# A change to a kernel

A Trainium2 kernel in Tile for eight cores. Each change is traced through the code before it is run; then its result is given, and at the end why.

## The kernel

This version passes the check below.

~~~python
import concourse.bass as bass
from concourse import mybir
from concourse.libnrt import PhysicalAddress, get_dma_mask_from_physical, logical_to_physical_core_id
from concourse.masks import make_identity
BF = mybir.dt.bfloat16
F32 = mybir.dt.float32
OP = mybir.AluOpType
ACTF = mybir.ActivationFunctionType
AX = mybir.AxisListType.X
ENG = mybir.EngineType
NCH = 4
PIX = 16
C = 48
def input_shard_spec():
    return {"x": (("core_a", "core_b"), "hbm", None, None)}
def _phys(arm, r):
    base = arm.logical - arm.logical % 8
    return logical_to_physical_core_id(base + r, arm.node_id_4, trn_type="TRN2")
def fl(ap):
    return ap.rearrange("p a b -> p (a b)")
class K:
    pass
def prep_loads(tc, k, ins):
    nc = tc.nc
    p = k.const
    k.wqkv_bf = p.tile([49, 144], BF, name="wqkv_bf")
    k.w1_bf = p.tile([49, 192], BF, name="w1_bf")
    k.gb = p.tile([49, 4], BF, name="gb")
    k.wpb = p.tile([128, 2, C], BF, name="wpb")
    k.b2 = p.tile([128, 2, C], BF, name="b2")
    k.w2a = p.tile([128, C], BF, name="w2a")
    k.w2b = p.tile([128, 2, C], BF, name="w2b")
    k.brev = p.tile([128, 8, 24], BF, name="brev")
    k.bias = p.tile([128, 3, 64], BF, name="bias")
    v = nc.vector
    v.memset(k.gb[:], 1.0)
    v.memset(k.wpb[:], 0.0)
    v.memset(k.b2[:], 0.0)
    v.memset(k.w2b[:], 0.0)
    q1, q2 = nc.scalar, nc.gpsimd
    row = lambda ap: ap.unsqueeze(0)
    col = lambda ap: ap.unsqueeze(1)
    q1.dma_start(out=k.wqkv_bf[0:48, :], in_=ins["L0_conv_qkv_w"][:, :])
    q1.dma_start(out=k.wqkv_bf[48:49, :], in_=row(ins["L0_conv_qkv_b"][:]))
    q2.dma_start(out=k.gb[0:48, 0:1], in_=col(ins["L0_conv_norm1_g"][:]))
    q2.dma_start(out=k.gb[0:48, 1:2], in_=col(ins["L0_conv_norm1_b"][:]))
    tab = ins["L0_conv_rel_bias_table"]
    for par in range(2):
        for mi in range(8):
            src = bass.AP(tab[:, :].tensor, tab[:, :].offset + mi * 3, [[45, 8], [45, 8], [1, 24]])
            (q1 if mi % 2 else nc.sync).dma_start(out=k.brev[par * 64 + mi * 8:par * 64 + mi * 8 + 8, :, :], in_=src)
    q2.dma_start(out=k.gb[0:48, 2:3], in_=col(ins["L0_conv_norm2_g"][:]))
    q2.dma_start(out=k.gb[0:48, 3:4], in_=col(ins["L0_conv_norm2_b"][:]))
    q2.dma_start(out=k.w1_bf[0:48, :], in_=ins["L0_conv_fc1_w"][:, :])
    q2.dma_start(out=k.w1_bf[48:49, :], in_=row(ins["L0_conv_fc1_b"][:]))
    for h in range(2):
        b = 64 * h
        q1.dma_start(out=k.wpb[b:b + 48, h, :], in_=ins["L0_conv_proj_w"][:, :])
        q1.dma_start(out=k.wpb[b + 48:b + 49, h, :], in_=row(ins["L0_conv_proj_b"][:]))
        q2.dma_start(out=k.b2[b + 48:b + 49, h, :], in_=row(ins["L0_conv_fc2_b"][:]))
        q2.dma_start(out=k.w2b[b:b + 64, h, :], in_=ins["L0_conv_fc2_w"][128:192, :])
    q2.dma_start(out=k.w2a[:, :], in_=ins["L0_conv_fc2_w"][0:128, :])
def prep_compute(tc, k):
    nc = tc.nc
    p, v, g, t = k.const, nc.vector, nc.gpsimd, nc.tensor
    k.idf = p.tile([64, 64], F32, name="idf")
    make_identity(nc, k.idf[:])
    k.idb = p.tile([128, 128], BF, name="idb")
    make_identity(nc, k.idb[:])
    k.jj = p.tile([128, 2, 64], BF, name="jj")
    g.memset(k.jj[:], 0.0)
    for par in range(2):
        a = k.jj[64 * par:64 * par + 64, :, :]
        g.affine_select(out=a, in_=a, compare_op=OP.not_equal, fill=1.0, base=-63,
                        pattern=[[0, 2], [1, 64]], channel_multiplier=1)
    k.mhalf = p.tile([128, PIX], F32, name="mhalf")
    v.memset(k.mhalf[:], -0.5)
    G = p.tile([49, 2, 2, 64], F32, name="G")
    v.memset(G[:], 0.0)
    for n in range(2):
        for h in range(2):
            v.tensor_scalar(out=G[:, n, h, 0:49], in0=k.idf[0:49, 0:49], scalar1=k.gb[:, 2 * n:2 * n + 1], scalar2=None, op0=OP.mult)
            v.tensor_copy(out=G[0:48, n, h, 48:49], in_=k.gb[0:48, 2 * n + 1:2 * n + 2])
    wqkv = p.tile([49, 144], F32, name="wqkv")
    v.tensor_copy(out=wqkv[:], in_=k.wqkv_bf[:])
    ps = k.psm.tile([128, 512], F32, name="pm")
    t.matmul(ps[:, 0:144], lhsT=fl(G[:, 0, :, :]), rhs=wqkv[:], start=True, stop=True)
    k.wvb = p.tile([128, 2, C], BF, name="wvb")
    v.memset(k.wvb[:], 0.0)
    for h in range(2):
        v.tensor_copy(out=k.wvb[64 * h:64 * h + 64, h, :], in_=ps[64 * h:64 * h + 64, 96:144])
    wqk = p.tile([64, 96], F32, name="wqk")
    v.tensor_copy(out=wqk[:], in_=ps[0:64, 0:96])
    ps2 = k.psm.tile([128, 512], F32, name="pm")
    for i in range(6):
        t.transpose(ps2[0:16, 64 * i:64 * i + 64], wqk[:, 16 * i:16 * i + 16], k.idf[:])
    wT = p.tile([16, 2, 3, 2, 64], F32, name="wT")
    for d in range(2):
        v.tensor_copy(out=wT[:, :, :, d, :], in_=ps2[0:16, 0:384].rearrange("p (a h c) -> p a h c", a=2, h=3))
    ps3 = k.psm.tile([128, 512], F32, name="pm")
    for h in range(3):
        t.matmul(ps3[:, 64 * h:64 * h + 64], lhsT=fl(wT[:, 0, h, :, :]), rhs=wT[:, 1, h, 0, :], start=True, stop=True)
    k.AB = p.tile([128, 3, 2, 64], BF, name="AB")
    v.memset(k.AB[:], 0.0)
    for h in range(2):
        v.tensor_scalar(out=k.AB[64 * h:64 * h + 64, :, h, :], in0=ps3[64 * h:64 * h + 64, 0:192].rearrange("p (h c) -> p h c", h=3),
                        scalar1=0.25, scalar2=None, op0=OP.mult)
    v.tensor_copy(out=k.bias[:].rearrange("p h (i j) -> p i j h", i=8), in_=k.brev[:].rearrange("p i (j h) -> p i j h", j=8))
    k.G = G
def prep_mlp(tc, k):
    nc = tc.nc
    p, v, t = k.const, nc.vector, nc.tensor
    w1 = p.tile([49, 192], F32, name="w1")
    v.tensor_copy(out=w1[:], in_=k.w1_bf[:])
    ps = k.psm.tile([128, 512], F32, name="pm")
    t.matmul(ps[:, 0:192], lhsT=fl(k.G[:, 1, :, :]), rhs=w1[:], start=True, stop=True)
    k.w1q = p.tile([128, 2, 128], BF, name="w1q")
    k.w1b = p.tile([128, 2, 64], BF, name="w1b")
    v.memset(k.w1q[:], 0.0)
    v.memset(k.w1b[:], 0.0)
    for h in range(2):
        s = slice(64 * h, 64 * h + 64)
        v.tensor_copy(out=k.w1q[s, h, :], in_=ps[s, 0:128])
        v.tensor_copy(out=k.w1b[s, h, :], in_=ps[s, 128:192])
    rs = p.tile([128, 2], F32, name="rs")
    v.tensor_reduce(out=rs[:], in_=k.wpb[:], op=OP.add, axis=AX)
    v.tensor_scalar(out=rs[:], in0=rs[:], scalar1=1.0 / C, scalar2=None, op0=OP.mult)
    k.wpc = p.tile([128, 2, C], BF, name="wpc")
    v.tensor_tensor(out=k.wpc[:], in0=k.wpb[:], in1=rs[:].unsqueeze(2).broadcast_to([128, 2, C]), op=OP.subtract)
    k.wpf = p.tile([128, 2, C], BF, name="wpf")
    v.tensor_tensor(out=k.wpf[:], in0=k.wpb[:], in1=k.b2[:], op=OP.add)
def ln1(tc, k, c, eng):
    nc = tc.nc
    v, g, w = nc.vector, nc.gpsimd, k.work
    px = slice(PIX * c, PIX * c + PIX)
    xs, xc = k.xs[:, px, :], k.xc[:, px, :]
    s1 = w.tile([128, PIX], F32, name="s1")
    v.tensor_reduce(out=s1[:], in_=xs, op=OP.add, axis=AX)
    v.tensor_scalar(out=s1[:], in0=s1[:], scalar1=1.0 / C, scalar2=None, op0=OP.mult)
    bc = lambda a: a[:].unsqueeze(2).broadcast_to([128, PIX, C])
    eng.tensor_tensor(out=xc, in0=xs, in1=bc(s1), op=OP.subtract)
    sq = w.tile([128, PIX, C], BF, name="sq")
    eng.tensor_tensor(out=sq[:], in0=xc, in1=xc, op=OP.mult)
    ss = w.tile([128, PIX], F32, name="ss")
    v.tensor_reduce(out=ss[:], in_=sq[:], op=OP.add, axis=AX)
    v.tensor_scalar(out=ss[:], in0=ss[:], scalar1=1.0 / C, scalar2=1e-5, op0=OP.mult, op1=OP.add)
    rstd = w.tile([128, PIX], F32, name="rstd")
    g.tensor_tensor(out=rstd[:], in0=ss[:], in1=k.mhalf[:], op=OP.pow)
    eng.tensor_tensor(out=k.xn[:, c].rearrange("p j a e -> p a j e")[:, :, :, 0:C], in0=xc.rearrange("p (a j) e -> p a j e", a=2),
                      in1=rstd[:].rearrange("p (a j) -> p a j", a=2).unsqueeze(3).broadcast_to([128, 2, 8, C]), op=OP.mult)
def attn(tc, k, c, ycopy):
    nc = tc.nc
    v, a, t, w = nc.vector, nc.scalar, nc.tensor, k.work
    pT = k.psm.tile([128, 8, 128], BF, name="pb")
    for j in range(8):
        t.transpose(pT[:, j, :], fl(k.xn[:, c, j]), k.idb[:])
    xT = w.tile([128, 8, 2, 8, 8], BF, name="xT")
    pTv = pT[:].rearrange("p j (s w i) -> p s w j i", s=2, w=8)
    for sd in range(2):
        v.tensor_copy(out=xT[:, :, sd], in_=pTv[:, sd])
    xTw = xT[:].rearrange("p w s j i -> p w (s j i)")
    y = w.tile([128, 3, 8, 2, 64], BF, name="y")
    n = 0
    for jh in range(2):
        for h in range(3):
            py = k.psm.tile([128, 512], F32, name="pm")
            t.matmul(py[:], lhsT=fl(k.AB[:, h, :, :]), rhs=xTw[:, 4 * jh:4 * jh + 4, :], start=True, stop=True)
            o = y[:, h, 4 * jh:4 * jh + 4].rearrange("p a b c -> p (a b c)")
            if ycopy[n]:
                a.copy(out=o, in_=py[:])
            else:
                v.tensor_copy(out=o, in_=py[:])
            n += 1
    vt = k.vt[c % 2]
    for hf in range(2):
        pv = k.psm.tile([128, 512], F32, name="pm")
        for w4 in range(4):
            t.matmul(pv[:, 96 * w4:96 * w4 + 96], lhsT=xTw[:, 4 * hf + w4, :], rhs=k.wvb[:], start=True, stop=True)
        v.tensor_copy(out=vt[:, 8 * hf:8 * hf + 8, :, 0:16], in_=pv[:, 0:384].rearrange("p (a h d) -> p a h d", a=8, h=3))
    PT = w.tile([128, 2, 8, 3, 64], BF, name="PT")
    for gr in range(4):
        S = k.pss.tile([128, 2, 512], F32, name="S")
        for par in range(2):
            r = slice(64 * par, 64 * par + 64)
            t.matmul(S[:, par, 0:384], lhsT=fl(k.jj[r, :, :]),
                     rhs=k.bias[r].rearrange("p h n -> p (h n)").unsqueeze(1).broadcast_to([64, 2, 192]), start=True, stop=False)
        for wi in range(2):
            for s in range(2):
                for par in range(2):
                    r = slice(64 * par, 64 * par + 64)
                    wr = 2 * gr + wi
                    t.matmul(S[64 * s:64 * s + 64, par, 192 * wi:192 * wi + 192], lhsT=xTw[r, wr, 64 * s:64 * s + 64],
                             rhs=y[r, :, wr, s, :].rearrange("p h (j i) -> p h i j", j=8),
                             start=False, stop=(wi == 1))
        a.activation(out=PT[:, :, 2 * gr:2 * gr + 2].rearrange("p a w h n -> p a (w h n)"), in_=S[:, :, 0:384], func=ACTF.Exp)
    o = k.ot[c % 2]
    for s in range(2):
        O = k.psm.tile([128, 512], F32, name="pm")
        r = slice(64 * s, 64 * s + 64)
        for w4 in range(4):
            for par in range(2):
                for h in range(3):
                    for wp in range(2):
                        wr = 2 * w4 + wp
                        b = (w4 * 2 + par) * 51 + h * 17
                        t.matmul(O[64 * wp:64 * wp + 64, b:b + 17], lhsT=PT[r, par, wr, h, :], rhs=vt[r, 2 * wr + par, h, :],
                                 start=True, stop=True)
        Ov = O[:, 0:408].rearrange("p (a h d) -> p a h d", a=8, h=3)
        rl = k.rl[:, c, s]
        v.reciprocal(out=rl, in_=Ov[:, :, :, 16])
        v.tensor_tensor(out=o[:, s].rearrange("p a b e -> p (a b) e")[:, :, 0:48].rearrange("p a (h d) -> p a h d", h=3),
                        in0=Ov[:, :, :, 0:16], in1=rl.unsqueeze(3).broadcast_to([128, 8, 3, 16]), op=OP.mult)
    pO = k.psm.tile([128, 8, 128], BF, name="pb")
    for s in range(2):
        for w4 in range(4):
            t.transpose(pO[:, 4 * s + w4, :], o[:, s, w4].rearrange("p a e -> p (a e)"), k.idb[:])
    OT = k.keep.tile([128, 8, 128], BF, name="OT")
    v.tensor_copy(out=OT[:], in_=pO[:])
    return fl(OT[:]).rearrange("p (t j) -> p j t", j=8)
def mlp(tc, k, c, OTv):
    nc = tc.nc
    v, a, t, w, g = nc.vector, nc.scalar, nc.tensor, k.work, nc.gpsimd
    xcv = k.xc[:].rearrange("p (w j) e -> p w j e", j=8)
    xsv = k.xs[:].rearrange("p (w j) e -> p w j e", j=8)
    rsv = k.res[:].rearrange("p (w j) e -> p w j e", j=8)
    x2n = k.x2n[c % 2]
    pT = k.psm.tile([128, 8, 128], BF, name="pb")
    x2T = w.tile([128, 8, 128], BF, name="x2T")
    G1 = w.tile([128, 2, 2, 512], BF, name="G1")
    G2 = w.tile([128, 2, 512], BF, name="G2")
    H2 = None
    for jh in range(2):
        js = slice(4 * jh, 4 * jh + 4)
        X = k.psm.tile([128, 2, 4, 64], F32, name="pm")
        Xf = X[:].rearrange("p a b e -> p (a b e)")[:, 0:384].rearrange("p (a b e) -> p a b e", a=2, b=4)
        t.matmul(Xf, lhsT=k.idb[:], rhs=xcv[:, 2 * c:2 * c + 2, js, :], start=True, stop=False)
        for j in range(4):
            t.matmul(Xf[:, :, j, :], lhsT=OTv[:, 4 * jh + j], rhs=k.wpc[:], start=False, stop=(j == 3))
        sq = w.tile([128, 2, 4, C], BF, name="sq2")
        a.activation(out=sq[:], in_=Xf, func=ACTF.Square)
        ss = w.tile([128, 2, 4], F32, name="ss2")
        v.tensor_reduce(out=ss[:], in_=sq[:], op=OP.add, axis=AX)
        v.tensor_scalar(out=ss[:], in0=ss[:], scalar1=1.0 / C, scalar2=1e-5, op0=OP.mult, op1=OP.add)
        rstd = w.tile([128, 2, 4], F32, name="rstd2")
        g.tensor_tensor(out=rstd[:], in0=ss[:], in1=k.mhalf[:, 0:8].rearrange("p (a b) -> p a b", a=2), op=OP.pow)
        v.tensor_tensor(out=x2n[:, js, :, 0:C].rearrange("p j a e -> p a j e"), in0=Xf,
                        in1=rstd[:].unsqueeze(3).broadcast_to([128, 2, 4, C]), op=OP.mult)
        for j in range(4):
            t.transpose(pT[:, 4 * jh + j, :], x2n[:, 4 * jh + j].rearrange("p a e -> p (a e)"), k.idb[:])
        v.tensor_copy(out=x2T[:, js, :], in_=pT[:, js, :])
        H1 = k.pss.tile([128, 2, 512], F32, name="S")
        for q in range(2):
            t.matmul(H1[:, q, :], lhsT=k.w1q[:, q, :], rhs=x2T[:, js, :], start=True, stop=True)
        a.activation(out=G1[:, jh], in_=H1[:], func=ACTF.Gelu)
    H2 = k.pss.tile([128, 2, 512], F32, name="S")
    for jh in range(2):
        t.matmul(H2[:, jh, :], lhsT=fl(k.w1b[:]), rhs=x2T[:, 4 * jh:4 * jh + 4, :], start=True, stop=True)
    a.activation(out=G2[:], in_=H2[:], func=ACTF.Gelu)
    for jh in range(2):
        js = slice(4 * jh, 4 * jh + 4)
        Y = k.psm.tile([128, 512], F32, name="pm")
        Yf = Y[:, 0:384].rearrange("p (a b e) -> p a b e", a=2, b=4)
        t.matmul(Yf, lhsT=k.idb[:], rhs=xsv[:, 2 * c:2 * c + 2, js, :], start=True, stop=False)
        for j in range(4):
            t.matmul(Yf[:, :, j, :], lhsT=OTv[:, 4 * jh + j], rhs=k.wpf[:], start=False, stop=False)
            ts = slice(128 * j, 128 * j + 128)
            for q in range(2):
                t.matmul(Yf[:, q, j, :], lhsT=G1[:, jh, q, ts], rhs=k.w2a[:], start=False, stop=False)
            t.matmul(Yf[:, :, j, :], lhsT=G2[:, jh, ts], rhs=k.w2b[:], start=False, stop=(j == 3))
        v.tensor_copy(out=rsv[:, 2 * c:2 * c + 2, js, :], in_=Yf)
def ship(tc, k, cc, c, out):
    nc = tc.nc
    px = slice(PIX * c, PIX * c + PIX)
    of = out.rearrange("b (q h) w c -> (b q) h w c", q=2)
    for arm in tc.SwitchCoreId([ENG.Pool, ENG.SP], n=256):
        rank = arm.logical % 8
        dst = _phys(arm, 0)
        pa = PhysicalAddress.from_phys(dst)
        if rank != 0:
            mask = get_dma_mask_from_physical(arm.pa.phys, dst)
            cc.remote_dma(out_ap=k.every[:, rank - 1, px, :].rearrange("p a b -> p (a b)"), in_ap=k.res[:, px, :].rearrange("p a b -> p (a b)"),
                          remote_sem=cc.sems[c], pid=pa.pnc, routing_id=pa.rid, dma_engine_mask=mask)
        else:
            if c == 0:
                cc.wait_entry_barrier(synchronizes=[k.every[:]])
            tot = sum(bin(get_dma_mask_from_physical(_phys(arm, s), dst)).count("1") for s in range(1, 8))
            cc.wait_inc(cc.sems[c], tot, acquire=[k.every[:, :, px, :]])
            for sd in range(2):
                h = slice(64 * sd, 64 * sd + 64)
                wx = slice(64 * sd + PIX * c, 64 * sd + PIX * c + PIX)
                nc.sync.dma_start(out=of[0][:, wx, :], in_=k.res[h, px, :])
                for r in range(1, 8):
                    nc.sync.dma_start(out=of[r][:, wx, :], in_=k.every[h, r - 1, px, :])
def kernel(tc, ins, outs):
    nc = tc.nc
    k = K()
    x = ins["x"]
    with tc.sbuf_pool(name="const", bufs=1) as k.const, tc.sbuf_pool(name="work", bufs=2) as k.work, \
            tc.sbuf_pool(name="keep", bufs=4) as k.keep, \
            tc.psum_pool(name="pss", bufs=2) as k.pss, tc.psum_pool(name="psm", bufs=2) as k.psm:
        p = k.const
        k.xs = p.tile([128, 64, C], BF, name="xs")
        k.xc = p.tile([128, 64, C], BF, name="xc")
        k.xn = p.tile([128, NCH, 8, 2, 64], BF, name="xn")
        k.res = p.tile([128, 64, C], BF, name="res")
        k.every = p.tile([128, 7, 64, C], BF, name="every")
        k.rl = p.tile([128, NCH, 2, 8, 3], F32, name="rl")
        k.vt = [p.tile([128, 16, 3, 17], BF, name="vt%d" % i) for i in range(2)]
        k.ot = [p.tile([128, 2, 4, 2, 64], BF, name="ot%d" % i) for i in range(2)]
        k.x2n = [p.tile([128, 8, 2, 64], BF, name="x2n%d" % i) for i in range(2)]
        for c in range(NCH):
            px = slice(PIX * c, PIX * c + PIX)
            for sd in range(2):
                nc.sync.dma_start(out=k.xs[64 * sd:64 * sd + 64, px, :], in_=x[0, :, 64 * sd + PIX * c:64 * sd + PIX * c + PIX, :])
        with tc.collective(replica_groups=[list(range(8))], shared_outs=[k.every[:]], sems=NCH) as cc:
            prep_loads(tc, k, ins)
            nc.vector.memset(k.xn[:].rearrange("p c j a e -> p (c j a) e")[:, :, 48:64], 1.0)
            for i in range(2):
                nc.vector.memset(k.vt[i][:, :, :, 16:17], 1.0)
                nc.vector.memset(k.ot[i][:, :, :, :, 48:64], 1.0)
                nc.vector.memset(k.x2n[i][:, :, :, 48:64], 1.0)
            prep_compute(tc, k)
            ln1(tc, k, 0, nc.vector)
            for c in range(1, NCH):
                ln1(tc, k, c, nc.gpsimd)
            OT = {}
            for half in range(2):
                for c in (2 * half, 2 * half + 1):
                    OT[c] = attn(tc, k, c, [0, 1, 0, 1, 0, 1])
                if half == 0:
                    prep_mlp(tc, k)
                for c in (2 * half, 2 * half + 1):
                    mlp(tc, k, c, OT[c])
                    ship(tc, k, cc, c, outs[0])
~~~

## The check

Each version is built for the chip and then run in the instruction-level simulator with its race detector on. The run must end, and the outputs must be finite and agree with the reference within bounds. A version can fail by a data race, a semaphore race, a deadlock, NaN or inf, wrong values, a read of memory that it has not written, or a refusal by the build. The simulator fills memory that was never written with NaN and refuses most reads of bytes that still belong to an earlier tile. Tile gives a tile its slot at its first write; tiles of one tag take their slots in the order in which the code first writes them, while other ready work may be reordered; a deadlock over slots is found when the kernel is built. The race detector takes semaphore waits and drains, with what follows from them, as order. Queue order serves between TensorE's matmuls and transposes, except in the row-tile case below; on another engine it does not order a compute instruction's write after an earlier compute instruction's read, whatever the distance. It also counts as data races, when nothing orders them, two engines on one PSUM bank and 32-partition quadrant, reads included; two matmuls from different row tiles of one tiling mode into one bank and quadrant; and two Pool instructions in which different Q7 cores both read or both write the same 16 partitions, the cores being counted from each operand's start partition. A wait on an engine's compute instruction covers its earlier compute instructions. Most reads of SBUF or PSUM bytes last written under another tensor's name are refused, padding included.

## Change 1, to the kernel above

~~~diff
--- before.py
+++ after.py
@@ -22,136 +22,162 @@
     pass
 def prep_loads(tc, k, ins):
     nc = tc.nc
-    p = k.const
+    p, g = k.const, nc.gpsimd
     k.wqkv_bf = p.tile([49, 144], BF, name="wqkv_bf")
     k.w1_bf = p.tile([49, 192], BF, name="w1_bf")
     k.gb = p.tile([49, 4], BF, name="gb")
-    k.wpb = p.tile([128, 2, C], BF, name="wpb")
-    k.b2 = p.tile([128, 2, C], BF, name="b2")
+    k.wp1 = p.tile([49, C], BF, name="wp1")
+    k.b2r = p.tile([49, C], BF, name="b2r")
     k.w2a = p.tile([128, C], BF, name="w2a")
-    k.w2b = p.tile([128, 2, C], BF, name="w2b")
-    k.brev = p.tile([128, 8, 24], BF, name="brev")
-    k.bias = p.tile([128, 3, 64], BF, name="bias")
-    v = nc.vector
-    v.memset(k.gb[:], 1.0)
-    v.memset(k.wpb[:], 0.0)
-    v.memset(k.b2[:], 0.0)
-    v.memset(k.w2b[:], 0.0)
-    q1, q2 = nc.scalar, nc.gpsimd
+    k.w2r = p.tile([64, C], BF, name="w2r")
+    k.brev = p.tile([64, 8, 45], BF, name="brev")
+    g.memset(k.b2r[:], 0.0)
+    q = nc.sync
     row = lambda ap: ap.unsqueeze(0)
     col = lambda ap: ap.unsqueeze(1)
-    q1.dma_start(out=k.wqkv_bf[0:48, :], in_=ins["L0_conv_qkv_w"][:, :])
-    q1.dma_start(out=k.wqkv_bf[48:49, :], in_=row(ins["L0_conv_qkv_b"][:]))
-    q2.dma_start(out=k.gb[0:48, 0:1], in_=col(ins["L0_conv_norm1_g"][:]))
-    q2.dma_start(out=k.gb[0:48, 1:2], in_=col(ins["L0_conv_norm1_b"][:]))
-    tab = ins["L0_conv_rel_bias_table"]
-    for par in range(2):
-        for mi in range(8):
-            src = bass.AP(tab[:, :].tensor, tab[:, :].offset + mi * 3, [[45, 8], [45, 8], [1, 24]])
-            (q1 if mi % 2 else nc.sync).dma_start(out=k.brev[par * 64 + mi * 8:par * 64 + mi * 8 + 8, :, :], in_=src)
-    q2.dma_start(out=k.gb[0:48, 2:3], in_=col(ins["L0_conv_norm2_g"][:]))
-    q2.dma_start(out=k.gb[0:48, 3:4], in_=col(ins["L0_conv_norm2_b"][:]))
-    q2.dma_start(out=k.w1_bf[0:48, :], in_=ins["L0_conv_fc1_w"][:, :])
-    q2.dma_start(out=k.w1_bf[48:49, :], in_=row(ins["L0_conv_fc1_b"][:]))
-    for h in range(2):
-        b = 64 * h
-        q1.dma_start(out=k.wpb[b:b + 48, h, :], in_=ins["L0_conv_proj_w"][:, :])
-        q1.dma_start(out=k.wpb[b + 48:b + 49, h, :], in_=row(ins["L0_conv_proj_b"][:]))
-        q2.dma_start(out=k.b2[b + 48:b + 49, h, :], in_=row(ins["L0_conv_fc2_b"][:]))
-        q2.dma_start(out=k.w2b[b:b + 64, h, :], in_=ins["L0_conv_fc2_w"][128:192, :])
-    q2.dma_start(out=k.w2a[:, :], in_=ins["L0_conv_fc2_w"][0:128, :])
+    x = ins["x"]
+    xv = x.rearrange("b h (s w) c -> s (b h) (w c)", s=2)
+    n0 = PIX * C
+    q.dma_start(out=k.xs[:, 0:PIX, :], in_=xv[:, :, 0:n0])
+    a2 = nc.scalar
+    a2.dma_start(out=k.wqkv_bf[0:48, :], in_=ins["L0_conv_qkv_w"][:, :])
+    q.dma_start(out=k.gb[0:48, 0:1], in_=col(ins["L0_conv_norm1_g"][:]))
+    a2.dma_start(out=k.gb[0:48, 1:2], in_=col(ins["L0_conv_norm1_b"][:]))
+    q.dma_start(out=k.wqkv_bf[48:49, :], in_=row(ins["L0_conv_qkv_b"][:]))
+    tab = ins["L0_conv_rel_bias_table"][:, :]
+    w = 7 * 45 + 24
+    src = bass.AP(tab.tensor, tab.offset, [[3, 8], [45, 8], [1, w]])
+    q.dma_start(out=k.brev[:].rearrange("p a b -> p (a b)")[:, 0:w], in_=src)
+    q.dma_start(out=k.xs[:, PIX:2 * PIX, :], in_=xv[:, :, n0:2 * n0])
+    q.dma_start(out=k.xs[:, 2 * PIX:, :], in_=xv[:, :, 2 * n0:])
+    q.dma_start(out=k.gb[0:48, 2:3], in_=col(ins["L0_conv_norm2_g"][:]))
+    q.dma_start(out=k.gb[0:48, 3:4], in_=col(ins["L0_conv_norm2_b"][:]))
+    q.dma_start(out=k.wp1[0:48, :], in_=ins["L0_conv_proj_w"][:, :])
+    q.dma_start(out=k.wp1[48:49, :], in_=row(ins["L0_conv_proj_b"][:]))
+    q.dma_start(out=k.b2r[48:49, :], in_=row(ins["L0_conv_fc2_b"][:]))
+    q.dma_start(out=k.w1_bf[0:48, :], in_=ins["L0_conv_fc1_w"][:, :])
+    q.dma_start(out=k.w1_bf[48:49, :], in_=row(ins["L0_conv_fc1_b"][:]))
+    q.dma_start(out=k.w2a[:, :], in_=ins["L0_conv_fc2_w"][0:128, :])
+    q.dma_start(out=k.w2r[:, :], in_=ins["L0_conv_fc2_w"][128:192, :])
 def prep_compute(tc, k):
     nc = tc.nc
-    p, v, g, t = k.const, nc.vector, nc.gpsimd, nc.tensor
-    k.idf = p.tile([64, 64], F32, name="idf")
-    make_identity(nc, k.idf[:])
+    p, v, g, t, a = k.const, nc.vector, nc.gpsimd, nc.tensor, nc.scalar
+    k.cm = p.tile([64, 64], F32, name="cm")
+    g.memset(k.cm[:], -1.0 / C)
+    g.affine_select(out=k.cm[:], in_=k.cm[:], compare_op=OP.not_equal, fill=1.0 - 1.0 / C, base=0, pattern=[[-1, 64]], channel_multiplier=1)
+    k.G = p.tile([49, 2, 2, 64], F32, name="G")
+    g.memset(k.G[:], 0.0)
+    g.memset(k.G[32:49, :, :, 48:49], 1.0)
     k.idb = p.tile([128, 128], BF, name="idb")
     make_identity(nc, k.idb[:])
-    k.jj = p.tile([128, 2, 64], BF, name="jj")
-    g.memset(k.jj[:], 0.0)
-    for par in range(2):
-        a = k.jj[64 * par:64 * par + 64, :, :]
-        g.affine_select(out=a, in_=a, compare_op=OP.not_equal, fill=1.0, base=-63,
-                        pattern=[[0, 2], [1, 64]], channel_multiplier=1)
-    k.mhalf = p.tile([128, PIX], F32, name="mhalf")
-    v.memset(k.mhalf[:], -0.5)
-    G = p.tile([49, 2, 2, 64], F32, name="G")
-    v.memset(G[:], 0.0)
-    for n in range(2):
-        for h in range(2):
-            v.tensor_scalar(out=G[:, n, h, 0:49], in0=k.idf[0:49, 0:49], scalar1=k.gb[:, 2 * n:2 * n + 1], scalar2=None, op0=OP.mult)
-            v.tensor_copy(out=G[0:48, n, h, 48:49], in_=k.gb[0:48, 2 * n + 1:2 * n + 2])
+    k.mhalf = p.tile([128, 64], F32, name="mhalf")
+    g.memset(k.mhalf[:], -0.5)
+    g.memset(k.xn[:].rearrange("p c j a e -> p (c j a) e")[:, :, 48:64], 1.0)
+    jj = p.tile([64, 2, 64], BF, name="jj")
+    g.memset(jj[:], 0.0)
+    g.affine_select(out=jj[:], in_=jj[:], compare_op=OP.not_equal, fill=1.0, base=-63, pattern=[[0, 2], [1, 64]], channel_multiplier=1)
+    k.ii = p.tile([128, 2, 64], BF, name="ii")
+    for i in range(2):
+        for j in range(2):
+            r = slice(64 * i, 64 * i + 64)
+            g.tensor_copy(out=k.ii[r, j, :], in_=k.idb[r, r])
+    k.AB = p.tile([128, 3, 2, 64], BF, name="AB")
+    g.memset(k.AB[:], 0.0)
+    k.wvb = p.tile([128, 2, C], BF, name="wvb")
+    g.memset(k.wvb[:], 0.0)
+    for i in range(2):
+        g.memset(k.vt[i][:, :, :, 16:17], 1.0)
+        g.memset(k.ot[i][:, :, :, :, 48:64], 1.0)
+        g.memset(k.x2n[i][:, :, :, 48:64], 1.0)
     wqkv = p.tile([49, 144], F32, name="wqkv")
-    v.tensor_copy(out=wqkv[:], in_=k.wqkv_bf[:])
+    a.copy(out=wqkv[:], in_=k.wqkv_bf[:])
+    scale_rows(tc, k, 0)
     ps = k.psm.tile([128, 512], F32, name="pm")
-    t.matmul(ps[:, 0:144], lhsT=fl(G[:, 0, :, :]), rhs=wqkv[:], start=True, stop=True)
-    k.wvb = p.tile([128, 2, C], BF, name="wvb")
-    v.memset(k.wvb[:], 0.0)
+    t.matmul(ps[:, 0:C], lhsT=fl(k.G[:, 0, :, :]), rhs=wqkv[:, 96:144], start=True, stop=True)
+    ps2 = k.pss.tile([128, 2, 512], F32, name="S")
+    for i in range(6):
+        t.matmul(ps2[0:16, i // 3, 128 * (i % 3):128 * (i % 3) + 128], lhsT=wqkv[:, 16 * i:16 * i + 16], rhs=fl(k.G[:, 0, :, :]), start=True, stop=True)
+    wT = p.tile([16, 2, 3, 2, 64], F32, name="wT")
+    a.copy(out=wT[:].rearrange("p a b c d -> p a (b c d)"), in_=ps2[0:16, :, 0:384])
     for h in range(2):
-        v.tensor_copy(out=k.wvb[64 * h:64 * h + 64, h, :], in_=ps[64 * h:64 * h + 64, 96:144])
-    wqk = p.tile([64, 96], F32, name="wqk")
-    v.tensor_copy(out=wqk[:], in_=ps[0:64, 0:96])
-    ps2 = k.psm.tile([128, 512], F32, name="pm")
-    for i in range(6):
-        t.transpose(ps2[0:16, 64 * i:64 * i + 64], wqk[:, 16 * i:16 * i + 16], k.idf[:])
-    wT = p.tile([16, 2, 3, 2, 64], F32, name="wT")
-    for d in range(2):
-        v.tensor_copy(out=wT[:, :, :, d, :], in_=ps2[0:16, 0:384].rearrange("p (a h c) -> p a h c", a=2, h=3))
+        a.copy(out=k.wvb[64 * h:64 * h + 64, h, :], in_=ps[64 * h:64 * h + 64, 0:C])
     ps3 = k.psm.tile([128, 512], F32, name="pm")
     for h in range(3):
         t.matmul(ps3[:, 64 * h:64 * h + 64], lhsT=fl(wT[:, 0, h, :, :]), rhs=wT[:, 1, h, 0, :], start=True, stop=True)
-    k.AB = p.tile([128, 3, 2, 64], BF, name="AB")
-    v.memset(k.AB[:], 0.0)
     for h in range(2):
-        v.tensor_scalar(out=k.AB[64 * h:64 * h + 64, :, h, :], in0=ps3[64 * h:64 * h + 64, 0:192].rearrange("p (h c) -> p h c", h=3),
-                        scalar1=0.25, scalar2=None, op0=OP.mult)
-    v.tensor_copy(out=k.bias[:].rearrange("p h (i j) -> p i j h", i=8), in_=k.brev[:].rearrange("p i (j h) -> p i j h", j=8))
-    k.G = G
+        a.activation(out=k.AB[64 * h:64 * h + 64, :, h, :], in_=ps3[64 * h:64 * h + 64, 0:192].rearrange("p (h c) -> p h c", h=3),
+                     func=ACTF.Copy, scale=0.25)
+    pb = k.psm.tile([128, 512], F32, name="pm")
+    t.matmul(pb[:, 0:192].rearrange("p (i e) -> p i e", i=8), lhsT=fl(jj[:]), rhs=k.brev[:, :, 0:24], start=True, stop=True)
+    a.copy(out=k.bias[:].rearrange("p h (i j) -> p i j h", i=8), in_=pb[:, 0:192].rearrange("p (i j h) -> p i j h", i=8, j=8))
+def scale_rows(tc, k, n):
+    v = tc.nc.vector
+    gf = k.const.tile([48, 2], F32, name="gf%d" % n)
+    v.tensor_copy(out=gf[:], in_=k.gb[0:48, 2 * n:2 * n + 2])
+    v.tensor_scalar(out=k.G[0:48, n, :, 0:48], in0=k.cm[0:48, 0:48].unsqueeze(1).broadcast_to([48, 2, 48]), scalar1=gf[:, 0:1], scalar2=None, op0=OP.mult)
+    v.tensor_copy(out=k.G[0:48, n, :, 48:49], in_=gf[:, 1:2].unsqueeze(1).broadcast_to([48, 2, 1]))
 def prep_mlp(tc, k):
     nc = tc.nc
-    p, v, t = k.const, nc.vector, nc.tensor
+    p, v, t, g = k.const, nc.vector, nc.tensor, nc.gpsimd
+    scale_rows(tc, k, 1)
     w1 = p.tile([49, 192], F32, name="w1")
     v.tensor_copy(out=w1[:], in_=k.w1_bf[:])
     ps = k.psm.tile([128, 512], F32, name="pm")
     t.matmul(ps[:, 0:192], lhsT=fl(k.G[:, 1, :, :]), rhs=w1[:], start=True, stop=True)
-    k.w1q = p.tile([128, 2, 128], BF, name="w1q")
+    k.w1q = p.tile([128, 128], BF, name="w1q")
     k.w1b = p.tile([128, 2, 64], BF, name="w1b")
-    v.memset(k.w1q[:], 0.0)
-    v.memset(k.w1b[:], 0.0)
+    g.memset(k.w1b[:], 0.0)
+    v.tensor_copy(out=k.w1q[:], in_=ps[:, 0:128])
     for h in range(2):
         s = slice(64 * h, 64 * h + 64)
-        v.tensor_copy(out=k.w1q[s, h, :], in_=ps[s, 0:128])
         v.tensor_copy(out=k.w1b[s, h, :], in_=ps[s, 128:192])
-    rs = p.tile([128, 2], F32, name="rs")
-    v.tensor_reduce(out=rs[:], in_=k.wpb[:], op=OP.add, axis=AX)
+    rs = p.tile([49, 1], F32, name="rs")
+    v.tensor_reduce(out=rs[:], in_=k.wp1[:], op=OP.add, axis=AX)
     v.tensor_scalar(out=rs[:], in0=rs[:], scalar1=1.0 / C, scalar2=None, op0=OP.mult)
     k.wpc = p.tile([128, 2, C], BF, name="wpc")
-    v.tensor_tensor(out=k.wpc[:], in0=k.wpb[:], in1=rs[:].unsqueeze(2).broadcast_to([128, 2, C]), op=OP.subtract)
+    g.memset(k.wpc[:], 0.0)
     k.wpf = p.tile([128, 2, C], BF, name="wpf")
-    v.tensor_tensor(out=k.wpf[:], in0=k.wpb[:], in1=k.b2[:], op=OP.add)
-def ln1(tc, k, c, eng):
-    nc = tc.nc
-    v, g, w = nc.vector, nc.gpsimd, k.work
-    px = slice(PIX * c, PIX * c + PIX)
+    g.memset(k.wpf[:], 0.0)
+    k.w2b = p.tile([128, 2, C], BF, name="w2b")
+    g.memset(k.w2b[:], 0.0)
+    for h in range(2):
+        r = slice(64 * h, 64 * h + 49)
+        v.tensor_scalar(out=k.wpc[r, h, :], in0=k.wp1[:], scalar1=rs[:], scalar2=None, op0=OP.subtract)
+        v.tensor_tensor(out=k.wpf[r, h, :], in0=k.wp1[:], in1=k.b2r[:], op=OP.add)
+        v.tensor_copy(out=k.w2b[64 * h:64 * h + 64, h, :], in_=k.w2r[:])
+def ln1(tc, k, c0, c1, eng):
+    nc = tc.nc
+    v, g, a, w = nc.vector, nc.gpsimd, nc.scalar, k.work
+    n = (c1 - c0) * PIX
+    px = slice(PIX * c0, PIX * c1)
     xs, xc = k.xs[:, px, :], k.xc[:, px, :]
-    s1 = w.tile([128, PIX], F32, name="s1")
-    v.tensor_reduce(out=s1[:], in_=xs, op=OP.add, axis=AX)
-    v.tensor_scalar(out=s1[:], in0=s1[:], scalar1=1.0 / C, scalar2=None, op0=OP.mult)
-    bc = lambda a: a[:].unsqueeze(2).broadcast_to([128, PIX, C])
-    eng.tensor_tensor(out=xc, in0=xs, in1=bc(s1), op=OP.subtract)
-    sq = w.tile([128, PIX, C], BF, name="sq")
-    eng.tensor_tensor(out=sq[:], in0=xc, in1=xc, op=OP.mult)
-    ss = w.tile([128, PIX], F32, name="ss")
-    v.tensor_reduce(out=ss[:], in_=sq[:], op=OP.add, axis=AX)
-    v.tensor_scalar(out=ss[:], in0=ss[:], scalar1=1.0 / C, scalar2=1e-5, op0=OP.mult, op1=OP.add)
-    rstd = w.tile([128, PIX], F32, name="rstd")
-    g.tensor_tensor(out=rstd[:], in0=ss[:], in1=k.mhalf[:], op=OP.pow)
-    eng.tensor_tensor(out=k.xn[:, c].rearrange("p j a e -> p a j e")[:, :, :, 0:C], in0=xc.rearrange("p (a j) e -> p a j e", a=2),
-                      in1=rstd[:].rearrange("p (a j) -> p a j", a=2).unsqueeze(3).broadcast_to([128, 2, 8, C]), op=OP.mult)
+    s1 = k.s1[:, px]
+    sq = k.const.tile([128, n, C], F32, name="sq%d" % c0)
+    for c in range(c0, c1):
+        b = (c - c0) * PIX
+        cx = slice(PIX * c, PIX * c + PIX)
+        a.activation(out=sq[:, b:b + PIX, :], in_=k.xs[:, cx, :], func=ACTF.Square)
+        v.tensor_reduce(out=k.s1[:, cx], in_=k.xs[:, cx, :], op=OP.add, axis=AX)
+        v.tensor_reduce(out=k.ss[:, cx], in_=sq[:, b:b + PIX, :], op=OP.add, axis=AX)
+    ss = k.ss[:, px]
+    mu2 = w.tile([128, n], F32, name="mu2")
+    v.tensor_scalar(out=s1, in0=s1, scalar1=1.0 / C, scalar2=None, op0=OP.mult)
+    v.tensor_tensor(out=mu2[:], in0=s1, in1=s1, op=OP.mult)
+    v.tensor_scalar(out=ss, in0=ss, scalar1=1.0 / C, scalar2=1e-5, op0=OP.mult, op1=OP.add)
+    v.tensor_tensor(out=ss, in0=ss, in1=mu2[:], op=OP.subtract)
+    g.tensor_tensor(out=k.rstd[:, px], in0=ss, in1=k.mhalf[:, 0:n], op=OP.pow)
+    for c in range(c0, c1):
+        cx = slice(PIX * c, PIX * c + PIX)
+        (eng if c else v).tensor_tensor(out=k.xn[:, c].rearrange("p j a e -> p a j e")[:, :, :, 0:C],
+                                        in0=k.xs[:, cx, :].rearrange("p (a j) e -> p a j e", a=2),
+                                        in1=k.rstd[:, cx].rearrange("p (a j) -> p a j", a=2).unsqueeze(3).broadcast_to([128, 2, 8, C]), op=OP.mult)
+def center(tc, k, c):
+    cx = slice(PIX * c, PIX * c + PIX)
+    tc.nc.gpsimd.tensor_tensor(out=k.xc[:, cx, :], in0=k.xs[:, cx, :], in1=k.s1[:, cx].unsqueeze(2).broadcast_to([128, PIX, C]), op=OP.subtract)
 def attn(tc, k, c, ycopy):
     nc = tc.nc
     v, a, t, w = nc.vector, nc.scalar, nc.tensor, k.work
-    pT = k.psm.tile([128, 8, 128], BF, name="pb")
+    pT = k.pst.tile([128, 8, 128], BF, name="pb")
     for j in range(8):
         t.transpose(pT[:, j, :], fl(k.xn[:, c, j]), k.idb[:])
     xT = w.tile([128, 8, 2, 8, 8], BF, name="xT")
@@ -182,7 +208,7 @@
         S = k.pss.tile([128, 2, 512], F32, name="S")
         for par in range(2):
             r = slice(64 * par, 64 * par + 64)
-            t.matmul(S[:, par, 0:384], lhsT=fl(k.jj[r, :, :]),
+            t.matmul(S[:, par, 0:384], lhsT=fl(k.ii[r, :, :]),
                      rhs=k.bias[r].rearrange("p h n -> p (h n)").unsqueeze(1).broadcast_to([64, 2, 192]), start=True, stop=False)
         for wi in range(2):
             for s in range(2):
@@ -210,64 +236,74 @@
         v.reciprocal(out=rl, in_=Ov[:, :, :, 16])
         v.tensor_tensor(out=o[:, s].rearrange("p a b e -> p (a b) e")[:, :, 0:48].rearrange("p a (h d) -> p a h d", h=3),
                         in0=Ov[:, :, :, 0:16], in1=rl.unsqueeze(3).broadcast_to([128, 8, 3, 16]), op=OP.mult)
-    pO = k.psm.tile([128, 8, 128], BF, name="pb")
+    pO = k.pst.tile([128, 8, 128], BF, name="pb")
     for s in range(2):
         for w4 in range(4):
             t.transpose(pO[:, 4 * s + w4, :], o[:, s, w4].rearrange("p a e -> p (a e)"), k.idb[:])
     OT = k.keep.tile([128, 8, 128], BF, name="OT")
     v.tensor_copy(out=OT[:], in_=pO[:])
     return fl(OT[:]).rearrange("p (t j) -> p j t", j=8)
-def mlp(tc, k, c, OTv):
+def mlp_a(tc, k, c, OTv):
     nc = tc.nc
     v, a, t, w, g = nc.vector, nc.scalar, nc.tensor, k.work, nc.gpsimd
     xcv = k.xc[:].rearrange("p (w j) e -> p w j e", j=8)
-    xsv = k.xs[:].rearrange("p (w j) e -> p w j e", j=8)
-    rsv = k.res[:].rearrange("p (w j) e -> p w j e", j=8)
     x2n = k.x2n[c % 2]
-    pT = k.psm.tile([128, 8, 128], BF, name="pb")
-    x2T = w.tile([128, 8, 128], BF, name="x2T")
-    G1 = w.tile([128, 2, 2, 512], BF, name="G1")
-    G2 = w.tile([128, 2, 512], BF, name="G2")
-    H2 = None
+    ss = w.tile([128, 2, 2, 4], F32, name="ss2")
+    rstd = w.tile([128, 2, 2, 4], F32, name="rstd2")
+    Xs = []
     for jh in range(2):
         js = slice(4 * jh, 4 * jh + 4)
-        X = k.psm.tile([128, 2, 4, 64], F32, name="pm")
-        Xf = X[:].rearrange("p a b e -> p (a b e)")[:, 0:384].rearrange("p (a b e) -> p a b e", a=2, b=4)
+        X = k.psm.tile([128, 512], F32, name="pm")
+        Xf = X[:, 0:384].rearrange("p (a b e) -> p a b e", a=2, b=4)
+        Xs.append(Xf)
         t.matmul(Xf, lhsT=k.idb[:], rhs=xcv[:, 2 * c:2 * c + 2, js, :], start=True, stop=False)
         for j in range(4):
             t.matmul(Xf[:, :, j, :], lhsT=OTv[:, 4 * jh + j], rhs=k.wpc[:], start=False, stop=(j == 3))
         sq = w.tile([128, 2, 4, C], BF, name="sq2")
         a.activation(out=sq[:], in_=Xf, func=ACTF.Square)
-        ss = w.tile([128, 2, 4], F32, name="ss2")
-        v.tensor_reduce(out=ss[:], in_=sq[:], op=OP.add, axis=AX)
-        v.tensor_scalar(out=ss[:], in0=ss[:], scalar1=1.0 / C, scalar2=1e-5, op0=OP.mult, op1=OP.add)
-        rstd = w.tile([128, 2, 4], F32, name="rstd2")
-        g.tensor_tensor(out=rstd[:], in0=ss[:], in1=k.mhalf[:, 0:8].rearrange("p (a b) -> p a b", a=2), op=OP.pow)
-        v.tensor_tensor(out=x2n[:, js, :, 0:C].rearrange("p j a e -> p a j e"), in0=Xf,
-                        in1=rstd[:].unsqueeze(3).broadcast_to([128, 2, 4, C]), op=OP.mult)
+        v.tensor_reduce(out=ss[:, jh], in_=sq[:], op=OP.add, axis=AX)
+    ssf, rsf = ss[:].rearrange("p a b c -> p (a b c)"), rstd[:].rearrange("p a b c -> p (a b c)")
+    v.tensor_scalar(out=ssf, in0=ssf, scalar1=1.0 / C, scalar2=1e-5, op0=OP.mult, op1=OP.add)
+    g.tensor_tensor(out=rsf, in0=ssf, in1=k.mhalf[:, 0:16], op=OP.pow)
+    pT = k.pst.tile([128, 8, 128], BF, name="pb")
+    x2T = k.work.tile([128, 8, 128], BF, name="x2T")
+    for jh in range(2):
+        js = slice(4 * jh, 4 * jh + 4)
+        v.tensor_tensor(out=x2n[:, js, :, 0:C].rearrange("p j a e -> p a j e"), in0=Xs[jh],
+                        in1=rstd[:, jh].unsqueeze(3).broadcast_to([128, 2, 4, C]), op=OP.mult)
         for j in range(4):
             t.transpose(pT[:, 4 * jh + j, :], x2n[:, 4 * jh + j].rearrange("p a e -> p (a e)"), k.idb[:])
-        v.tensor_copy(out=x2T[:, js, :], in_=pT[:, js, :])
+    v.tensor_copy(out=x2T[:], in_=pT[:])
+    return x2T
+def mlp_b(tc, k, c, OTv, x2T):
+    nc = tc.nc
+    v, a, t, w = nc.vector, nc.scalar, nc.tensor, k.work
+    xsv = k.xs[:].rearrange("p (w j) e -> p w j e", j=8)
+    rsv = k.res[:].rearrange("p (w j) e -> p w j e", j=8)
+    G1 = w.tile([128, 2, 2, 512], BF, name="G1")
+    G2 = w.tile([128, 2, 512], BF, name="G2")
+    for jh in range(2):
+        js = slice(4 * jh, 4 * jh + 4)
         H1 = k.pss.tile([128, 2, 512], F32, name="S")
         for q in range(2):
-            t.matmul(H1[:, q, :], lhsT=k.w1q[:, q, :], rhs=x2T[:, js, :], start=True, stop=True)
+            t.matmul(H1[:, q, :], lhsT=k.w1q[64 * q:64 * q + 64, :], rhs=x2T[64 * q:64 * q + 64, js, :], start=True, stop=True)
         a.activation(out=G1[:, jh], in_=H1[:], func=ACTF.Gelu)
-    H2 = k.pss.tile([128, 2, 512], F32, name="S")
-    for jh in range(2):
-        t.matmul(H2[:, jh, :], lhsT=fl(k.w1b[:]), rhs=x2T[:, 4 * jh:4 * jh + 4, :], start=True, stop=True)
-    a.activation(out=G2[:], in_=H2[:], func=ACTF.Gelu)
+        if jh == 0:
+            H2 = k.pss.tile([128, 2, 512], F32, name="S")
+            for jj in range(2):
+                t.matmul(H2[:, jj, :], lhsT=fl(k.w1b[:]), rhs=x2T[:, 4 * jj:4 * jj + 4, :], start=True, stop=True)
+            a.activation(out=G2[:], in_=H2[:], func=ACTF.Gelu)
     for jh in range(2):
         js = slice(4 * jh, 4 * jh + 4)
         Y = k.psm.tile([128, 512], F32, name="pm")
         Yf = Y[:, 0:384].rearrange("p (a b e) -> p a b e", a=2, b=4)
-        t.matmul(Yf, lhsT=k.idb[:], rhs=xsv[:, 2 * c:2 * c + 2, js, :], start=True, stop=False)
         for j in range(4):
-            t.matmul(Yf[:, :, j, :], lhsT=OTv[:, 4 * jh + j], rhs=k.wpf[:], start=False, stop=False)
+            t.matmul(Yf[:, :, j, :], lhsT=OTv[:, 4 * jh + j], rhs=k.wpf[:], start=(j == 0), stop=False)
             ts = slice(128 * j, 128 * j + 128)
             for q in range(2):
                 t.matmul(Yf[:, q, j, :], lhsT=G1[:, jh, q, ts], rhs=k.w2a[:], start=False, stop=False)
             t.matmul(Yf[:, :, j, :], lhsT=G2[:, jh, ts], rhs=k.w2b[:], start=False, stop=(j == 3))
-        v.tensor_copy(out=rsv[:, 2 * c:2 * c + 2, js, :], in_=Yf)
+        v.tensor_tensor(out=rsv[:, 2 * c:2 * c + 2, js, :], in0=Yf, in1=xsv[:, 2 * c:2 * c + 2, js, :], op=OP.add)
 def ship(tc, k, cc, c, out):
     nc = tc.nc
     px = slice(PIX * c, PIX * c + PIX)
@@ -285,19 +321,17 @@
                 cc.wait_entry_barrier(synchronizes=[k.every[:]])
             tot = sum(bin(get_dma_mask_from_physical(_phys(arm, s), dst)).count("1") for s in range(1, 8))
             cc.wait_inc(cc.sems[c], tot, acquire=[k.every[:, :, px, :]])
+            nc.sync.dma_start(out=out.rearrange("b (q h) (s w) c -> (b q) s h (w c)", q=2, s=2)[0][:, :, PIX * c * C:(PIX * c + PIX) * C],
+                              in_=k.res[:, px, :])
             for sd in range(2):
-                h = slice(64 * sd, 64 * sd + 64)
-                wx = slice(64 * sd + PIX * c, 64 * sd + PIX * c + PIX)
-                nc.sync.dma_start(out=of[0][:, wx, :], in_=k.res[h, px, :])
-                for r in range(1, 8):
-                    nc.sync.dma_start(out=of[r][:, wx, :], in_=k.every[h, r - 1, px, :])
+                nc.sync.dma_start(out=of[1:8, :, 64 * sd + PIX * c:64 * sd + PIX * c + PIX, :].rearrange("r h w c -> h r (w c)"),
+                                  in_=k.every[64 * sd:64 * sd + 64, :, px, :].rearrange("p r w c -> p r (w c)"))
 def kernel(tc, ins, outs):
     nc = tc.nc
     k = K()
-    x = ins["x"]
     with tc.sbuf_pool(name="const", bufs=1) as k.const, tc.sbuf_pool(name="work", bufs=2) as k.work, \
             tc.sbuf_pool(name="keep", bufs=4) as k.keep, \
-            tc.psum_pool(name="pss", bufs=2) as k.pss, tc.psum_pool(name="psm", bufs=2) as k.psm:
+            tc.psum_pool(name="pss", bufs=2) as k.pss, tc.psum_pool(name="psm", bufs=3) as k.psm, tc.psum_pool(name="pst", bufs=1) as k.pst:
         p = k.const
         k.xs = p.tile([128, 64, C], BF, name="xs")
         k.xc = p.tile([128, 64, C], BF, name="xc")
@@ -305,30 +339,29 @@
         k.res = p.tile([128, 64, C], BF, name="res")
         k.every = p.tile([128, 7, 64, C], BF, name="every")
         k.rl = p.tile([128, NCH, 2, 8, 3], F32, name="rl")
+        k.s1 = p.tile([128, 64], F32, name="s1")
+        k.ss = p.tile([128, 64], F32, name="ss")
+        k.rstd = p.tile([128, 64], F32, name="rstd")
+        k.bias = p.tile([128, 3, 64], BF, name="bias")
         k.vt = [p.tile([128, 16, 3, 17], BF, name="vt%d" % i) for i in range(2)]
         k.ot = [p.tile([128, 2, 4, 2, 64], BF, name="ot%d" % i) for i in range(2)]
         k.x2n = [p.tile([128, 8, 2, 64], BF, name="x2n%d" % i) for i in range(2)]
-        for c in range(NCH):
-            px = slice(PIX * c, PIX * c + PIX)
-            for sd in range(2):
-                nc.sync.dma_start(out=k.xs[64 * sd:64 * sd + 64, px, :], in_=x[0, :, 64 * sd + PIX * c:64 * sd + PIX * c + PIX, :])
+        prep_loads(tc, k, ins)
         with tc.collective(replica_groups=[list(range(8))], shared_outs=[k.every[:]], sems=NCH) as cc:
-            prep_loads(tc, k, ins)
-            nc.vector.memset(k.xn[:].rearrange("p c j a e -> p (c j a) e")[:, :, 48:64], 1.0)
-            for i in range(2):
-                nc.vector.memset(k.vt[i][:, :, :, 16:17], 1.0)
-                nc.vector.memset(k.ot[i][:, :, :, :, 48:64], 1.0)
-                nc.vector.memset(k.x2n[i][:, :, :, 48:64], 1.0)
             prep_compute(tc, k)
-            ln1(tc, k, 0, nc.vector)
-            for c in range(1, NCH):
-                ln1(tc, k, c, nc.gpsimd)
-            OT = {}
+            ln1(tc, k, 0, 1, nc.vector)
+            ln1(tc, k, 1, 2, nc.gpsimd)
+            ln1(tc, k, 2, 4, nc.gpsimd)
+            for c in range(NCH):
+                center(tc, k, c)
+            prep_mlp(tc, k)
+            OT, st = {}, {}
             for half in range(2):
-                for c in (2 * half, 2 * half + 1):
+                cs = (2 * half, 2 * half + 1)
+                for c in cs:
                     OT[c] = attn(tc, k, c, [0, 1, 0, 1, 0, 1])
-                if half == 0:
-                    prep_mlp(tc, k)
-                for c in (2 * half, 2 * half + 1):
-                    mlp(tc, k, c, OT[c])
+                for c in cs:
+                    st[c] = mlp_a(tc, k, c, OT[c])
+                for c in cs:
+                    mlp_b(tc, k, c, OT[c], st[c])
                     ship(tc, k, cc, c, outs[0])
~~~

### Trace

1. The hunks, in order.
 - `prep_loads`: the x load moves in, as three sync DMAs through `xv`. `wpb`, `b2` and the padded `w2b` become compact `wp1`, `b2r`, `w2r`. `brev` becomes [64,8,45] with one DMA. The `gb` memset goes.
 - `prep_compute`: `cm` replaces `idf`. G gets the centring matrix, `ii` replaces `jj` in attention, bias comes from a matmul, copies move to ScalarE and memsets to Pool.
 - `scale_rows` is new. `prep_mlp`: `w1q` is [128,128]; `wpc`, `wpf`, `w2b` are built on chip.
 - `ln1`: variance is E[x²]−mean², and xn is left uncentred. `center` writes xc.
 - `attn`: tag `pb` moves to pool `pst`.
 - `mlp` splits into `mlp_a` and `mlp_b`. H1 uses K=64 row tiles, and Y loses its identity matmul.
 - `ship`: two DMA shapes change. `kernel`: pools, tiles and call order change.

2. Loads. `xv` is [2,64,3072], with element (s,h,48w+c) = x[0,h,64s+w,c]. The target row is 64s+h, pixel w, as before. The slices 0:768, 768:1536 and 1536:3072 match 16, 16 and 32 pixels. Out is [128,16,48] and in is [2,64,768]: the same 98304 elements in the same order. Does the builder want equal shapes? No line tells, so this is carried as a residual risk.

3. `brev`: the source is [[3,8],[45,8],[1,339]], so row 8mi+mj holds tab[3mi+45mj+f]. With f=45i+e that is tab[45(mj+i)+3mi+e], the old content. The largest index is 21+315+338=674 of 675. Reads `k.brev[:, :, 0:24]` reach flat 7·45+23=338, the last element written. The tail 339..359 is never read.

4. Who writes the unpadded tiles? `gb[0:48]` is loaded for all four columns, and row 48, now unset, is read nowhere since `gf` takes `k.gb[0:48, ...]`. `wp1` rows 0:48 and 48 are both loaded. `b2r` is zeroed before row 48 lands. `w2r` is fully loaded. These gpsimd-to-sync and scalar moves carry no cast if every input is bf16. qkv and proj weights already went by the scalar queue into BF tiles; the dtype of the norm vectors is not printed.

5. G. `cm` is −1/48 with 1−1/48 on the diagonal. G[0:48,n,h,0:48]=g·cm, column 48 holds beta, and `g.memset(k.G[32:49, :, :, 48:49], 1.0)` leaves a 1 at row 48. Rows 32..47 of that column are overwritten by beta afterwards. Cols 49:63 remain 0. The folded weight is Σ_k cm[k,m]·g_k·W[k,n], which centres an uncentred x·rstd. Row 48 gives betaᵀW+bias against the ones in `xn[...,48:64]`. Values hold.

6. Pool cores on G: the first memset starts at partition 0 and the second at 32, so partition 32 is core 2's, then core 0's. The Trainium skill's GPSIMD page says consecutive Pool instructions do not order the cores. Do they race? The bytes overlap, so Tile tracks a write-after-write and orders it by semaphore. The `ii` copies read `idb[r, r]` at 0 and 64, after `make_identity` wrote it: a tracked read-after-write. The two halves read disjoint partitions, so no read-read pair arises between them. `affine_select` on `jj` and `cm` keeps start 0. Closed.

7. q/k. `ps2[0:16, i//3, 128*(i%3):...]` takes lhsT [49,16] and rhs [49,128]; i=0..2 fill bank 0 up to 384, i=3..5 bank 1. The copy into wT as "p a (b c d)" is 384 wide, order (head, dup, channel). ps3 then uses wT[:,0,h] (128) and wT[:,1,h,0] (64). AB gets scale 0.25 by ScalarE, blocks on the diagonal, zeros by Pool first. Each start clears only bits, and nothing accumulates there.

8. Bias. `jj` has ones where p+j=63, so pb[64d+n]=brev[63−n]; both halves get the reversed rows. `ii[r]` then copies bias row n to S rows n and 64+n, where before the reversal sat in `jj`. bf16 values pass exactly. The two par matmuls write different banks of S.

9. PSUM. pss: 2 × 4 KiB = 4 banks; psm: `pm` 3 banks; pst: `pb` 1 bank. 8 of 8, exactly full. Can one `pb` slot jam? attn writes pT, xT copies it, and only then does pO follow; mlp_a's pT is released by one copy. No holder waits for a second `pb`. For `pm`: mlp_a(0) holds X0 and X1, and mlp_a(1) takes the third and waits for X0. X0 is freed by the x2n multiply, which needs rstd, from ss over X0 and X1, both already placed. No cycle. x2T has two slots for st[0] and st[1]; c=2's waits for mlp_b(0), earlier in code. keep has four slots for four OT tiles.

10. ln1. mean is s1/48, `ss`/48+1e-5−mean², all F32; for inputs of ordinary size cancellation is small. `sq0`, `sq1`, `sq2` are 3072, 3072, 6144 bytes, far inside SBUF. `center` reads s1 after its in-place scaling, and mlp_a's xcv reads xc after center. `mhalf[:,0:32]` fits [128,64].

11. prep_mlp. `wpc[64:113,1,:]` is written from `wp1[0:49]`: out starts at 64, both inputs at 0. The Vector page's held model treats input and output start quadrants separately, so a differing output start is an ordinary case; two inputs share quadrant 0. Zeros elsewhere come from Pool before. wpf row 48 is proj_b+fc2_b, other rows proj_w. The `w2b` halves match the old ones.

12. H1: `k.w1q[64*q:64*q+64, :]` against `x2T[64*q:...]` are row tiles 0 and 64, and may overlap in time. Same bank? `H1[:, q, :]` puts them in different banks, so no conflict. The previous occupant of each bank was read by ScalarE, and its read waited for PE, so reuse is ordered. Rows 49:63 of w1q are zero, from G.

13. Y. j=0's wpf matmul has start=True and covers only cols (a,0,e); the bank's bits are cleared in all four quadrants. Its w2a and w2b matmuls find set bits and add. At j=1, start=False meets clear bits and overwrites, then accumulates; likewise j=3, last. Does j=1 add an earlier tile's data? The Trainium skill's PSUM page names this idiom: first_mm only on the first matmul in the bank, later groups on disjoint columns overwriting. All matmuls are M=128 and on one queue, and all K=128, so order holds. Every one of 384 columns is written before `v.tensor_tensor(... in0=Yf, in1=xsv ...)`, with one PSUM input. That adds the x which the identity matmul added before.

14. ship. The rank 0 piece writes [2,64,768] from [128,16,48], rows 64s+h, cols 16c..16c+15 of half s. The other DMA is h, r, (w c) on both sides, [64,7,768]. wait_inc with acquire on `k.every[:, :, px, :]` still precedes both. `of` is still defined. prep_loads outside the collective touches neither `every` nor its semaphores.

15. Weighing. No certain fault was met. The riskiest accesses are Y's unstarted columns, closed by `start=(j == 0)` clearing the whole bank, and the reshaping DMAs, where element counts and order agree. The remaining doubt is a builder refusal over unequal DMA shapes. The forecast is a pass.

Verdict before the run: it passes the check (chance of passing: 80 in 100).

### Result

The version passed the check.

## Why change 1 passed

A near version read memory that it had not written, or went out of bounds:

~~~text
concourse.bass_interp.WorkerFailure: Worker process crashed during simulation: 1 (exit code 1), 2 (exit code 1), 3 (exit code 1), 4 (exit code 1), 5 (exit code 1), 6 (exit code 1), 7 (exit code 1), 8 (exit code 1)
Worker 1 raised RuntimeError: Attempt to read data for sbuf tensor b2r_132 (id: 26) accessed memory that's partially uninitialized
(The other workers' errors are in this exception's `raised`, and on stderr.)
~~~

From that version to this one:

~~~diff
--- before.py
+++ after.py
@@ -32,4 +32,5 @@
     k.w2r = p.tile([64, C], BF, name="w2r")
     k.brev = p.tile([64, 8, 45], BF, name="brev")
+    g.memset(k.b2r[:], 0.0)
     q = nc.sync
     row = lambda ap: ap.unsqueeze(0)
~~~

The place that could most easily have broken is the new compact tile `k.b2r`, [49, C]. Only one row of it is loaded: `q.dma_start(out=k.b2r[48:49, :], in_=row(ins["L0_conv_fc2_b"][:]))`. Yet `prep_mlp` reads all 49 rows in `v.tensor_tensor(out=k.wpf[r, h, :], in0=k.wp1[:], in1=k.b2r[:], op=OP.add)`.

Rows 0 to 47 get their bytes from `g.memset(k.b2r[:], 0.0)` alone. The memset covers the tile and precedes the load in code; both write row 48, so Tile orders the load after it and the bias survives. The zeros are also the right values: the 48 rows that they reach in each half of `wpf` must hold the projection weights unchanged.

The near version differs only by lacking that memset. Its message names `b2r_132` as "partially uninitialized", which fits a tile with row 48 written and 48 rows not. The reading instruction is not named; the `wpf` add is the only printed reader of `b2r`. The rule is the check's: a version can fail by a read of memory that it has not written, and this add's read of `b2r` is such a read without the memset. In the passing kernel before the change, `v.memset(k.b2[:], 0.0)` did this work for the padded `b2`.

On a chip. No chip run of this version is shown, and a pass in the simulator leaves that open.

The trace in hindsight. The forecast was right. Step 4 decided it: "`b2r` is zeroed before row 48 lands", the write that the near version lacks; step 11 gives the result for row 48 and the others.

Step 13's "all K=128" of Y's matmuls holds: `OTv`, `G1` and `G2` all have 128 partitions. Step 6's "The bytes overlap" holds for G.

Step 9's "mlp_a(1) takes the third and waits for X0" holds too: X0 and X1 of mlp_a(0) leave one of the three `pm` slots for mlp_a(1)'s first tile, and its second tile waits until the `x2n` multiply frees X0, so there is no cycle.

Steps 2 and 15 left DMA shapes to the builder, and step 4 left the norm dtype; the pass settles both for the build and simulator.

To carry over. When a tile that was zeroed whole is replaced by a compact one whose DMA fills only some rows, compare the rows written with the rows the later instruction reads, and find the line that writes the rest.
